# Moving the FFN's closing residual add from the vector engine to an accumulating DMA issued by GpSimd, with its completion counts, stores and row statistics

A Trainium2 kernel in raw Bass, reviewed for correctness before it was run.

## The reference

~~~python
import numpy as np
import jax
import jax.numpy as jnp
def _softmax(x, axis=-1):
    return jax.nn.softmax(x, axis=axis)
def _gelu(x):
    return jax.nn.gelu(x, approximate=True)
def _silu(x):
    return jax.nn.silu(x)
def _sigmoid(x):
    return jax.nn.sigmoid(x)
def _layernorm(x, axis=-1, eps=1e-05):
    m = jnp.mean(x, axis=axis, keepdims=True)
    v = jnp.var(x, axis=axis, keepdims=True)
    return (x - m) / jnp.sqrt(v + eps)
def _scatter_add(tgt, idx, src, axis=0):
    return tgt.at[idx].add(src)
def _segment_sum(src, seg, n):
    return jax.ops.segment_sum(src, seg, n)
kernel_name = 'mk_macaron_d1_jaxref_r4_f77b80'
def setup_inputs(seed: int=0):
    np.random.seed(seed)
    _w = jnp.asarray
    def _L0_attn_setup():
        import jax, jax.numpy as jnp
        import numpy as np
        B, S, D = (4, 512, 256)
        KD, VD = (256, 256)
        key = jax.random.key(seed)
        ks = jax.random.split(key, 9)
        sc_in = 1.0 / np.sqrt(D)
        sc_v = 1.0 / np.sqrt(VD)
        return {'x': jax.random.normal(ks[0], (B, S, D), dtype=jnp.float32), 'Wq': jax.random.normal(ks[1], (KD, D), dtype=jnp.float32) * sc_in, 'bq': jax.random.normal(ks[2], (KD,), dtype=jnp.float32) * 0.01, 'Wk': jax.random.normal(ks[3], (KD, D), dtype=jnp.float32) * sc_in, 'bk': jax.random.normal(ks[4], (KD,), dtype=jnp.float32) * 0.01, 'Wv': jax.random.normal(ks[5], (VD, D), dtype=jnp.float32) * sc_in, 'bv': jax.random.normal(ks[6], (VD,), dtype=jnp.float32) * 0.01, 'Wo': jax.random.normal(ks[7], (D, VD), dtype=jnp.float32) * sc_v, 'bo': jax.random.normal(ks[8], (D,), dtype=jnp.float32) * 0.01}
    _L0_attn_in = _L0_attn_setup()
    def _L0_ffn_setup():
        import jax, jax.numpy as jnp
        import numpy as np
        B, S, D = (4, 512, 256)
        P = 9
        DM = D // 4
        EPS = 1e-05
        def _mix(x, mix_kernel):
            xp = jnp.pad(x, ((0, 0), (1, 1), (0, 0)))
            return mix_kernel[0] * xp[:, :-2] + mix_kernel[1] * xp[:, 1:-1] + mix_kernel[2] * xp[:, 2:]
        def _layernorm(h, gamma, beta):
            mu = jnp.mean(h, axis=-1, keepdims=True)
            var = jnp.var(h, axis=-1, keepdims=True)
            return (h - mu) * jax.lax.rsqrt(var + EPS) * gamma + beta
        key = jax.random.key(seed)
        ks = jax.random.split(key, 12)
        sc_in = 1.0 / np.sqrt(D)
        sc_mid = 1.0 / np.sqrt(DM)
        return {'x': jax.random.normal(ks[0], (B, S, D), dtype=jnp.float32), 'mix_kernel': jax.random.normal(ks[1], (3, D), dtype=jnp.float32) * 0.5, 'W1': jax.random.normal(ks[2], (P, D, DM), dtype=jnp.float32) * sc_in, 'b1': jnp.zeros((P, DM), dtype=jnp.float32), 'W2': jax.random.normal(ks[3], (P, DM, D), dtype=jnp.float32) * sc_mid, 'b2': jnp.zeros((P, D), dtype=jnp.float32), 'Wo1': jax.random.normal(ks[4], (D, DM), dtype=jnp.float32) * sc_in, 'bo1': jnp.zeros((DM,), dtype=jnp.float32), 'Wo2': jax.random.normal(ks[5], (DM, P), dtype=jnp.float32) * sc_mid, 'bo2': jnp.zeros((P,), dtype=jnp.float32), 'gamma': jnp.ones((D,), dtype=jnp.float32), 'beta': jnp.zeros((D,), dtype=jnp.float32)}
    _L0_ffn_in = _L0_ffn_setup()
    _d = {'L0_attn_x': _L0_attn_in['x'], 'L0_attn_Wq': _L0_attn_in['Wq'], 'L0_attn_bq': _L0_attn_in['bq'], 'L0_attn_Wk': _L0_attn_in['Wk'], 'L0_attn_bk': _L0_attn_in['bk'], 'L0_attn_Wv': _L0_attn_in['Wv'], 'L0_attn_bv': _L0_attn_in['bv'], 'L0_attn_Wo': _L0_attn_in['Wo'], 'L0_attn_bo': _L0_attn_in['bo'], 'L0_ffn_mix_kernel': _L0_ffn_in['mix_kernel'], 'L0_ffn_W1': _L0_ffn_in['W1'], 'L0_ffn_b1': _L0_ffn_in['b1'], 'L0_ffn_W2': _L0_ffn_in['W2'], 'L0_ffn_b2': _L0_ffn_in['b2'], 'L0_ffn_Wo1': _L0_ffn_in['Wo1'], 'L0_ffn_bo1': _L0_ffn_in['bo1'], 'L0_ffn_Wo2': _L0_ffn_in['Wo2'], 'L0_ffn_bo2': _L0_ffn_in['bo2'], 'L0_ffn_gamma': _L0_ffn_in['gamma'], 'L0_ffn_beta': _L0_ffn_in['beta']}
    _x0 = _d['L0_attn_x']
    _d['L0_attn_x'] = jax.random.normal(jax.random.fold_in(jax.random.key(seed), 1), (2, 4096, 256), dtype=_x0.dtype)
    del _x0
    return _d
def reference(L0_attn_x, L0_attn_Wq, L0_attn_bq, L0_attn_Wk, L0_attn_bk, L0_attn_Wv, L0_attn_bv, L0_attn_Wo, L0_attn_bo, L0_ffn_mix_kernel, L0_ffn_W1, L0_ffn_b1, L0_ffn_W2, L0_ffn_b2, L0_ffn_Wo1, L0_ffn_bo1, L0_ffn_Wo2, L0_ffn_bo2, L0_ffn_gamma, L0_ffn_beta):
    def _L0_attn_ref(x, Wq, bq, Wk, bk, Wv, bv, Wo, bo):
        import jax, jax.numpy as jnp
        import numpy as np
        B, S, D = (4, 512, 256)
        KD, VD = (256, 256)
        q = jnp.einsum('bsd,kd->bsk', x, Wq) + bq
        k = jnp.einsum('bsd,kd->bsk', x, Wk) + bk
        v = jnp.einsum('bsd,vd->bsv', x, Wv) + bv
        scores = jnp.einsum('bqk,bsk->bqs', q, k) / jnp.sqrt(jnp.float32(KD))
        sign_mask = jnp.sign(scores)
        sign_mask = sign_mask + (sign_mask == 0).astype(jnp.float32)
        seq = scores.shape[-1]
        causal = jnp.tril(jnp.ones((seq, seq), dtype=bool))
        masked = jnp.where(causal, scores * sign_mask, -jnp.inf)
        weights = jax.nn.softmax(masked, axis=2)
        out = jnp.einsum('bqs,bsv->bqv', weights, v)
        return jnp.einsum('bqv,dv->bqd', out, Wo) + bo
    def _L0_ffn_ref(x, mix_kernel, W1, b1, W2, b2, Wo1, bo1, Wo2, bo2, gamma, beta):
        import jax, jax.numpy as jnp
        import numpy as np
        B, S, D = (4, 512, 256)
        P = 9
        DM = D // 4
        EPS = 1e-05
        def _mix(x, mix_kernel):
            xp = jnp.pad(x, ((0, 0), (1, 1), (0, 0)))
            return mix_kernel[0] * xp[:, :-2] + mix_kernel[1] * xp[:, 1:-1] + mix_kernel[2] * xp[:, 2:]
        def _layernorm(h, gamma, beta):
            mu = jnp.mean(h, axis=-1, keepdims=True)
            var = jnp.var(h, axis=-1, keepdims=True)
            return (h - mu) * jax.lax.rsqrt(var + EPS) * gamma + beta
        x_mixed = _mix(x, mix_kernel)
        h = jnp.einsum('bsd,pdm->bspm', x_mixed, W1) + b1
        stacked_paths = jnp.einsum('bspm,pmd->bspd', h, W2) + b2
        scores = jnp.tanh(x_mixed @ Wo1 + bo1) @ Wo2 + bo2
        idx = jnp.argmax(scores, axis=-1)
        weights = jax.nn.one_hot(idx, P, dtype=stacked_paths.dtype)
        collapsed = jnp.einsum('bspd,bsp->bsd', stacked_paths, weights)
        return _layernorm(x + collapsed, gamma, beta)
    x = L0_attn_x
    x = x + 0.5 * _L0_ffn_ref(_layernorm(x, axis=-1), L0_ffn_mix_kernel, L0_ffn_W1, L0_ffn_b1, L0_ffn_W2, L0_ffn_b2, L0_ffn_Wo1, L0_ffn_bo1, L0_ffn_Wo2, L0_ffn_bo2, L0_ffn_gamma, L0_ffn_beta)
    x = x + _L0_attn_ref(_layernorm(x, axis=-1), L0_attn_Wq, L0_attn_bq, L0_attn_Wk, L0_attn_bk, L0_attn_Wv, L0_attn_bv, L0_attn_Wo, L0_attn_bo)
    x = x + 0.5 * _L0_ffn_ref(_layernorm(x, axis=-1), L0_ffn_mix_kernel, L0_ffn_W1, L0_ffn_b1, L0_ffn_W2, L0_ffn_b2, L0_ffn_Wo1, L0_ffn_bo1, L0_ffn_Wo2, L0_ffn_bo2, L0_ffn_gamma, L0_ffn_beta)
    return x
_drawn_inputs = setup_inputs
def setup_inputs(seed=0):
    import zlib
    import numpy as np
    out = dict(_drawn_inputs(seed))
    spreads = {'L0_ffn_b1': (0.0, 0.1),
     'L0_ffn_b2': (0.0, 0.1),
     'L0_ffn_bo1': (0.0, 0.1),
     'L0_ffn_bo2': (0.0, 0.1),
     'L0_ffn_gamma': (1.0, 0.2),
     'L0_ffn_beta': (0.0, 0.1)}
    factors = {'L0_attn_bq': 47.499, 'L0_attn_bk': 30.766, 'L0_attn_bv': 2.688, 'L0_attn_bo': 3.399}
    for name, (base, spread) in spreads.items():
        noise = np.random.default_rng([zlib.crc32(name.encode()), seed]).standard_normal(out[name].shape)
        drawn = base * np.exp(spread * noise) if base else spread * noise
        out[name] = jnp.asarray(drawn.astype(out[name].dtype))
    for name, factor in factors.items():
        out[name] = (out[name] * factor).astype(out[name].dtype)
    return out
~~~

## The kernel before

This version passed the check below.

Parts that the change does not touch are left out, as marked.

~~~python
import concourse.bass as bass
from concourse import mybir
from contextlib import ExitStack
F32 = mybir.dt.float32
F16 = mybir.dt.float16
BF16 = mybir.dt.bfloat16
ALU = mybir.AluOpType
ACT = mybir.ActivationFunctionType
AX = mybir.AxisListType
P = 128
B, S, D = 2, 4096, 256
NP, DM = 9, 64
DC = D // P
TT = 512
SUB = TT // P
NTT = B * S // TT
NT = S // TT
HC = (DM + NP * DM) // P
EPS = 1e-5
XS = 64.0
WS = 64.0
QS = 32.0
BETA = 1.0 / 16
US = 2.0 ** -19
P_LOG = 8.317766166719343
MASKED = -1e30
SETS = 7
EARLY = 5
RING = 10
STATS, ROWS, MIX, ROUTE, HIDDEN = 6, 5, 3, 2, 1
FIRST = ROUTE + 1
GROUPS = ((0, 2), (2, 2), (4, 1))
GROUP_OF = (0, 0, 1, 1, 2)
LAST = HC - 1
XBUF = 3
MASK_LOADS = 3
def macaron(nc, x, Wq, bq, Wk, bk, Wv, bv, Wo, bo, mix, W1, b1, W2, b2, Wo1, bo1, Wo2, bo2,
            gamma, beta, out):
    x1 = nc.dram_tensor("x1_scratch", (B, S, D), F32, kind="Internal").ap()
    x2 = nc.dram_tensor("x2_scratch", (B, S, D), F32, kind="Internal").ap()
    oh_d = nc.dram_tensor("oh_scratch", (2, NP, TT), F16, kind="Internal").ap()
# ... lines 42 to 45 left out
    with ctx:
        def sb(name, shape, dt=F32):
            return ctx.enter_context(nc.sbuf_tensor(name, shape, dt))
        def sem(name):
            return ctx.enter_context(nc.semaphore(name))
# ... lines 51 to 65 left out
        NTC = S + 2
# ... lines 67 to 75 left out
        X_AT = RING * SUB * TT - NT * SUB * D
        assert f1.at <= X_AT
        X = R1[:, X_AT:]
        N = R3[:, :]
# ... lines 80 to 150 left out
        PS = ctx.enter_context(nc.psum_tensor("PS", [P, 8, TT], F32))
        H_BANKS = 3
# ... lines 153 to 156 left out
        waited = sem("waited")
        weights_in, w2_in, w2_cleared = sem("weights_in"), sem("w2_in"), sem("w2_cleared")
        attention_weights_in = sem("attention_weights_in")
        pool_const, fold_step, folded, woT_psum = sem("pool_const"), sem("fold_step"), sem("folded"), sem("woT_psum")
        fold_sums_done, wqk_hi_done, fold_done = sem("fold_sums_done"), sem("wqk_hi_done"), sem("fold_done")
        woT_done, wqk_psum, wvo_psum = sem("woT_done"), sem("wqk_psum"), sem("wvo_psum")
        x_in = [sem(f"x_in{i}") for i in range(NT)]
        kmix_ready, w1_step, w2_step = sem("kmix_ready"), sem("w1_step"), sem("w2_step")
        w1_ready, w2_ready = sem("w1_ready"), sem("w2_ready")
        n_stat, n_var, n_eps, n_rstd, n_neg, n_shift, n_done = (
            sem("n_" + s) for s in ("stat", "var", "eps", "rstd", "neg", "shift", "done"))
        a_stat, a_var, a_eps, a_rstd, a_neg, a_part, a_shift, a_done = (
            sem("a_" + s) for s in ("stat", "var", "eps", "rstd", "neg", "part", "shift", "done"))
        nT_psum, nT_done, edges_set = sem("nT_psum"), sem("nT_done"), sem("edges_set")
        xa_done, mix_part, mix_done = sem("xa_done"), sem("mix_part"), sem("mix_done")
        xhi_done, xlo_done = sem("xhi_done"), sem("xlo_done")
        h0_psum, h_psum, hb_done, tanh_done = sem("h0_psum"), sem("h_psum"), sem("hb_done"), sem("tanh_done")
        route_psum, route_step, oh_done = sem("route_psum"), sem("route_step"), sem("oh_done")
        ohT_psum, ohT_done, oh_stored, mask_in = sem("ohT_psum"), sem("ohT_done"), sem("oh_stored"), [sem("mask_in0"), sem("mask_in1")]
        hm_done, hhi_done, hlo_done = sem("hm_done"), sem("hhi_done"), sem("hlo_done")
        o_psum, y_done, sq_done, r_eps, r_rstd = (sem("o_psum"), sem("y_done"), sem("sq_done"), sem("r_eps"),
                                                  sem("r_rstd"))
        scaled_done, xb_done, x1_done, stored = sem("scaled_done"), sem("xb_done"), sem("x1_done"), sem("stored")
        a_hi, a_lo, aT_psum, aT_hi, aT_lo = sem("a_hi"), sem("a_lo"), sem("aT_psum"), sem("aT_hi"), sem("aT_lo")
        q_psum, q_hi_done, spare_free = sem("q_psum"), sem("q_hi_done"), [sem("spare_free0"), sem("spare_free1")]
        s_psum, abs_done, tri_done, max_done = sem("s_psum"), sem("abs_done"), sem("tri_done"), sem("max_done")
        maxT_psum, maxrow_psum = sem("maxT_psum"), sem("maxrow_psum")
        sub_done, exp_done, phi_done, plo_done = sem("sub_done"), sem("exp_done"), sem("phi_done"), sem("plo_done")
        u_hi_done, wvo_step = sem("u_hi_done"), sem("wvo_step")
        pv_done, u_done, out_psum, rden_done = sem("pv_done"), sem("u_done"), sem("out_psum"), sem("rden_done")
        a_in = sem("a_in")
        f_in = [sem(f"f_in{i}") for i in range(EARLY)]
        f_stat, f_var, f_eps, f_rstd, f_neg, f_shift, f_scaled = (
            sem("f_" + s) for s in ("stat", "var", "eps", "rstd", "neg", "shift", "scaled"))
        a_rows = [sem(f"a_rows{i}") for i in range(EARLY)]
        xr_in, x2_done, x2_stored = sem("xr_in"), sem("x2_done"), sem("x2_stored")
        x2_sums, x1_sums = sem("x2_sums"), sem("x1_sums")
        block = ctx.enter_context(nc.Block())
        W1_LOADS, W2_LOADS, ATTENTION_LOADS = 10, 5, 8
        POOL_CONSTS = NP + 6
        def wait_apart(eng, semaphore, value):
            eng.wait_ge(semaphore, value)
            eng.sem_inc(waited, 1)
        BLOCKS = SUB * NT * (NT + 1) // 2
        def within(eng, value, largest):
            if isinstance(value, int):
                return value
# ... lines 204 to 212 left out
        SPARE = 2 * NT
        def has_next(j, n):
            return not isinstance(j, int) or j + n < NT
        KEYS = 3
        def has_keys(j):
            return not isinstance(j, int) or EARLY <= j + KEYS < NT
        def key_bank(t):
            return 4 if t % 2 == 0 else 0
        SPARE_BANK = 6
# ... lines 222 to 226 left out
        def has_o(j):
            return not isinstance(j, int) or j >= 1
        def is_int(j, value):
            return isinstance(j, int) and j == value
# ... lines 231 to 238 left out
        AHEAD_KEYS = 3
        LATE_BANK = 4
        last_banks = PS[:, 4:6, :]
        AHEAD_ROWS = 2
# ... lines 243 to 249 left out
        def over_pairs(eng, j, pair):
# ... lines 251 to 253 left out
            if is_int(j, NT - 1):
                for m in range(1, j - 1):
                    pair(m)
            elif not is_int(j, 2):
                with eng.Fori(1, j - 1) as m:
                    pair(m)
        def use(ph, t):
            return ph * NTT + t
        def on(t):
            return 0 <= t < NTT
        def rows_on(ph, t):
            return on(t) and not (ph == 1 and t < AHEAD_ROWS)
        def mix_on(ph, t):
            return on(t) and not (ph == 1 and t == 0)
        def x_rows(t):
            return cols(X, t % NT * SUB * D, SUB * D)
        def n_rows(t):
            return cols(N, t % NT * SUB * D, SUB * D)
        def loads(ph, t):
            return (ph * (NTT // NT) + t // NT + 1) - (1 if ph == 1 and t % NT < EARLY else 0)
        def early(ph, t):
            return ph == 1 and t < EARLY
        def rows_set(ph, t):
            return FIRST_SET + t if early(ph, t) else t % 2
        def counted(ph, t):
            return ph * (NTT - EARLY) + t
        def first_of(ph, t):
            k = t - (NTT - EARLY)
            return [k] if ph == 0 and 0 <= k < EARLY else []
        def out_banks(t):
            return ps_n if t == NTT - 1 else ps_o
        def turns():
            return range(-STATS, NTT + 1)
        FIRST_SET = 2
        assert FIRST_SET + EARLY == SETS
        FOLD = NTT - ROWS
        h_order = []
        for ph in range(2):
            for t in turns():
                h_order += [(use(ph, t + HIDDEN), c) for c in range(1, HC)] if on(t + HIDDEN) else []
                h_order += [(use(ph, t + FIRST), 0)] if on(t + FIRST) else []
        h_bank = {x: i % H_BANKS for i, x in enumerate(h_order)}
        h_before = {x: h_order[i - H_BANKS] if i >= H_BANKS else None for i, x in enumerate(h_order)}
        def chunk(a, t, c, n=1):
            return cols(a, (t % 2 * HC + c) * TT, n * TT)
        def whole(ph, c):
            return c == LAST
        def groups_before(ph, t):
            return use(ph, t) * (len(GROUPS) - 1)
        def masked_chunk(t, c, n=1):
            return cols(hm, (c + (t % 2 if c == LAST else 0)) * TT, n * TT)
        @block.sync
        def _(sp):
            def load(dst, src, landed, columns=False):
                sp.dma_start(dst, src, allow_slow_non_contiguous=columns).then_inc(landed, 16)
# ... lines 309 to 337 left out
                load(wo_s.rearrange("p (c d) -> p c d", c=DC), Wo.rearrange("(c p) d -> p c d", p=P), landed)
                load(bo_b[:, :], bo.partition_broadcast(P), landed)
            def ffn(ph, src, dst):
                def load_rows(t):
                    sp.dma_start(rows4(x_rows(t)), dram_tile(src, t)).then_inc(x_in[t % NT], 16)
                def spread(t):
                    g = use(ph, t)
                    there, m = oh_d[t % 2], chunk(mask, t, 0, HC).rearrange("p (c s) -> p c s", c=HC)
                    sp.wait_ge(ohT_done, g + 1)
                    if g >= 2:
                        sp.wait_ge(mask_in[g % 2], 16 * MASK_LOADS * (g // 2))
                    sp.dma_start(there, oh_t[:, :]).then_inc(oh_stored, 16)
                    if g >= 2:
                        sp.wait_ge(hm_done, HC * (g - 1))
                    sp.wait_ge(edges_set, 2 * ph + 1)
                    sp.wait_ge(oh_stored, 16 * (g + 1))
                    sp.dma_start(m[DM:P, :, :], there[0::2, :].unsqueeze(0).to_broadcast([DM, HC, TT]))\
                        .then_inc(mask_in[g % 2], 16)
                    sp.dma_start(m[0:DM, 1:, :], there[1::2, :].unsqueeze(0).to_broadcast([DM, HC - 1, TT]))\
                        .then_inc(mask_in[g % 2], 16)
                    sp.dma_start(m[0:NP, 0, :], there).then_inc(mask_in[g % 2], 16)
                def store(t):
                    g = use(ph, t)
                    sp.wait_ge(x1_done, g + 1)
                    if g >= 1:
                        sp.wait_ge(stored, 16 * g)
                    sp.dma_start(dram_tile(dst, t), rows4(n_rows(t))).then_inc(stored, 16)
                for t in range(NT) if ph == 0 else ():
                    load_rows(t)
                    if t == 2:
                        load_weights()
                for t in turns():
                    if on(t + ROUTE):
                        spread(t + ROUTE)
                    if ph == 0 and t == 1:
                        load_attention_weights()
                    if on(t - 1):
                        store(t - 1)
                        if ph == 1 and t == 1:
                            sp.wait_ge(x2_stored, 16 * NTT + 1)
                        if on(t - 1 + NT):
                            load_rows(t - 1 + NT)
                        elif ph == 0 and t - 1 + NT - NTT < EARLY:
                            load_first(x1_t, 0, [t - 1 + NT - NTT])
            def load_first(src, i, tiles):
                for t in tiles:
                    sp.dma_start(rows4(rows_in[t]), dram_tile(src, i + t)).then_inc(f_in[t], 16)
            def attention(b):
# ... lines 386 to 424 left out
                if b == B - 1:
                    sp.wait_ge(pv_done, blocks(sp, b, NT - 1, 2) + SUB)
                    for t in range(EARLY, NT):
                        sp.dma_start(rows4(x_rows(t)), dram_tile(x2_t, t)).then_inc(x_in[t % NT], 16)
                store(NT - 1)
            sp.sem_inc(x2_stored, 1)
# ... lines 431 to 436 left out
        def _(pool):
            g = nc.gpsimd
            g.memset(th[DM:DM + 1, :], 1.0).then_inc(pool_const, 1)
            pool.wait_ge(pool_const, 1)
            g.memset(ident[:, :], 0.0).then_inc(pool_const, 1)
            g.memset(tri[:, :], 0.0).then_inc(pool_const, 1)
            g.memset(half[:, :], -0.5).then_inc(pool_const, 1)
            for e in range(NP):
                g.memset(prio[:, :, e:e + 1], float(NP - e)).then_inc(pool_const, 1)
            pool.wait_ge(pool_const, NP + 4)
            g.affine_select(out=ident[:, :], in_=ident[:, :], compare_op=ALU.not_equal, fill=1.0,
                            base=0, pattern=[[-1, P]], channel_multiplier=1).then_inc(pool_const, 1)
            g.affine_select(out=tri[:, :], in_=tri[:, :], compare_op=ALU.is_ge, fill=MASKED,
                            base=0, pattern=[[1, P]], channel_multiplier=-1).then_inc(pool_const, 1)
            def inverse_root(var_ready, eps_done, rstd_done, i, value, scale=1.0):
                wait_apart(pool, var_ready, value)
                g.tensor_scalar(veps[:, i, :], mv[:, i, :, 1], scale ** -2, EPS * scale ** -2, ALU.mult, ALU.add)\
                    .then_inc(eps_done, 1)
                pool.wait_ge(eps_done, value)
                g.tensor_tensor(rstd[:, i, :], veps[:, i, :], half[:, :], ALU.pow).then_inc(rstd_done, 1)
            def norm_scale(value, i, sems, scale=1.0):
                var_ready, eps_done, rstd_done, neg_done, shift_done = sems
                inverse_root(var_ready, eps_done, rstd_done, i, value, scale)
                g.tensor_scalar(neg[:, i, :], mv[:, i, :, 0], -1.0, None, ALU.mult).then_inc(neg_done, 1)
                wait_apart(pool, neg_done, value)
                pool.wait_ge(rstd_done, value)
                g.tensor_tensor(shift[:, i, :], neg[:, i, :], rstd[:, i, :], ALU.mult).then_inc(shift_done, 1)
            def ffn(ph):
                def result_scale(t):
                    k = use(ph, t)
                    pool.wait_ge(sq_done, k + 1)
                    g.tensor_scalar(y_var[:, :], y_sq[:, :], 1.0 / D, EPS, ALU.mult, ALU.add).then_inc(r_eps, 1)
                    pool.wait_ge(r_eps, k + 1)
                    if k >= 1:
                        pool.wait_ge(scaled_done, k)
                    g.tensor_tensor(y_rstd[:, :], y_var[:, :], half[:, :], ALU.pow).then_inc(r_rstd, 1)
                def residual(t):
                    k = use(ph, t)
                    if ph == 0 and t == 0:
                        pool.wait_ge(w2_ready, 1)
                    pool.wait_ge(n_done, k + 1)
                    if t < NTT - 1:
                        pool.wait_ge(hm_done, HC * (k + 1) + 1)
                    g.tensor_tensor(rows4(x_rows(t)), rows4(x_rows(t)),
                                    beta_b[:, :].unsqueeze(1).to_broadcast([P, SUB, D]), ALU.add).then_inc(xb_done, 1)
                def turn(t):
                    if on(t - 1):
                        result_scale(t - 1)
                    if on(t):
                        residual(t)
                    if on(t + STATS) and not early(ph, t + STATS):
                        k = use(ph, t + STATS)
                        if k >= 2:
                            pool.wait_ge(n_done, k - 1)
                        norm_scale(counted(ph, t + STATS) + 1, rows_set(ph, t + STATS),
                                   (n_var, n_eps, n_rstd, n_neg, n_shift))
                    elif first_of(ph, t):
                        first_scales(0, first_of(ph, t))
                for t in turns():
                    turn(t)
            def attention(b):
                def key_scale(t, i):
                    if t > EARLY:
                        pool.wait_ge(a_done, b * (NT - EARLY) + t - EARLY)
                    value = b * (NT - EARLY) + t - EARLY + 1
                    norm_scale(value, i, (a_var, a_eps, a_rstd, a_neg, a_part), scale=XS)
                    wait_apart(pool, a_part, value)
                    g.tensor_scalar(shift[:, i, :], shift[:, i, :], XS * BETA, None, ALU.add).then_inc(a_shift, 1)
                def key_low(t):
                    pool.wait_ge(a_hi, b * NT + t + 1)
                    g.tensor_tensor(cols(KV_lo, t * SUB * D, SUB * D), rows_in[t], cols(KV_hi, t * SUB * D, SUB * D),
                                    ALU.subtract).then_inc(a_lo, 1)
                if b == 0:
                    pool.wait_ge(x1_done, NTT)
                for t in range(EARLY):
                    key_low(t)
                for t in range(EARLY, NT):
                    key_scale(t, FIRST_SET)
                    key_low(t)
                pool.wait_ge(a_done, (b + 1) * (NT - EARLY))
                first_scales(b + 1, range(EARLY))
            def first_scales(n, tiles):
                for t in tiles:
                    value, i = n * EARLY + t + 1, FIRST_SET + t
                    norm_scale(value, i, (f_var, f_eps, f_rstd, f_neg, f_shift))
                    g.tensor_scalar(key_rstd[:, t, :], rstd[:, i, :], XS, None, ALU.mult)
                    wait_apart(pool, f_shift, value)
                    g.tensor_scalar(key_shift[:, t, :], shift[:, i, :], XS, XS * BETA, ALU.mult, ALU.add)\
                        .then_inc(f_scaled, 1)
            ffn(0)
            for b in range(B):
                attention(b)
            ffn(1)
        @block.vector
        def _(dve):
            v = nc.vector
            v.memset(w2_s[:, 0:D], 0.0).then_inc(w2_cleared, 1)
# ... lines 534 to 546 left out
            def prepare_second():
                w2h, w2l = (w[:, :, :].rearrange("p a b -> p (a b)") for w in (w2_hi, w2_lo))
                dve.wait_ge(w2_in, 16 * W2_LOADS)
                v.tensor_reduce(w2_mean[:, :], w2_s.rearrange("p (c d) -> p c d", c=HC), AX.X, ALU.add)\
                    .then_inc(w2_step, 1)
                v.tensor_scalar(gamma_b[:, :], gamma_b[:, :], 0.5, None, ALU.mult)
# ... lines 553 to 556 left out
                for c in range(HC):
                    ins = v.tensor_scalar(cols(w2_s, c * D, D), cols(w2_s, c * D, D), w2_mean[:, c:c + 1], None, ALU.add)
                ins.then_inc(w2_step, 1)
                dve.wait_ge(w2_step, 3)
# ... lines 561 to 565 left out
            def fold_offsets():
# ... lines 567 to 573 left out
                v.scalar_tensor_tensor(out=off_s[:, 0:3 * DC], in0=off_s[:, 0:3 * DC], scalar=-1.0 / D,
                                       in1=bqkv_s[:, 0:3 * DC], op0=ALU.mult, op1=ALU.add).then_inc(fold_step, 1)
            def fold_products():
                dve.wait_ge(wqk_hi_done, 1)
# ... lines 578 to 582 left out
                for c in range(DC):
                    ins = v.scalar_tensor_tensor(out=wvo_f[:, c, :], in0=bo_b[:, :], scalar=1.0 / (D * BETA),
                                                 in1=PS[:, 6, c * D:(c + 1) * D], op0=ALU.mult, op1=ALU.add)
                ins.then_inc(wvo_step, 1)
                dve.wait_ge(wvo_step, 1)
# ... lines 588 to 623 left out
            def mixed_before(ph, t, c):
                dve.wait_ge(xa_done, DC * use(ph, t) + c + 1)
                v.scalar_tensor_tensor(out=cols(xm, c * TT, TT), in0=cols(nT, c * NTC + t % NT * TT, TT),
                                       scalar=kmix[:, c, 0:1], in1=cols(xm, c * TT, TT), op0=ALU.mult, op1=ALU.add)\
                    .then_inc(mix_part, 1)
            def mixed_behind(ph, t, c):
# ... lines 630 to 632 left out
                v.scalar_tensor_tensor(out=cols(xm, c * TT, TT), in0=cols(nT, c * NTC + t % NT * TT + 2, TT),
                                       scalar=kmix[:, c, 2:3], in1=cols(xm, c * TT, TT), op0=ALU.mult, op1=ALU.add)\
                    .then_inc(mix_done, 1)
            def mixed_low(ph, t):
# ... lines 637 to 646 left out
            def ffn(ph):
# ... lines 648 to 651 left out
                def input_sum(t, u):
                    n = counted(ph, t)
                    if u == 0:
                        dve.wait_ge(x_in[t % NT], 16 * loads(ph, t))
                        if n >= 2:
                            dve.wait_ge(n_shift, n - 1)
                    ins = v.bn_stats(st[:, rows_set(ph, t), u, :], cols(x_rows(t), u * D, D))
                    if u == SUB - 1:
                        ins.then_inc(n_stat, 1)
                def input_moments(t):
                    n = counted(ph, t)
                    if ph == 0:
                        row_moments(rows_set(ph, t), n_stat, n_var, n + 1)
                        return
                    dve.wait_ge(x2_sums, SUB * NTT)
                    dve.wait_ge(n_shift, n - 1)
                    for u in range(SUB):
                        ins = v.bn_aggr(mv[:, rows_set(ph, t), u, :], sums_at(t, u))
                    ins.then_inc(n_var, 1)
                def result(t):
                    dve.wait_ge(o_psum, use(ph, t) + 1)
                    v.scalar_tensor_tensor(out=n_rows(t), in0=out_banks(t).rearrange("p a b -> p (a b)"),
                                           scalar=1.0 / (XS * WS), in1=n_rows(t), op0=ALU.mult, op1=ALU.add)\
                        .then_inc(y_done, 1)
                def result_scaled(t):
                    dve.wait_ge(r_rstd, use(ph, t) + 1)
                    for u in range(SUB):
                        at = cols(n_rows(t), u * D, D)
                        ins = v.scalar_tensor_tensor(out=at, in0=at, scalar=y_rstd[:, u:u + 1], in1=gamma_b[:, :],
                                                     op0=ALU.mult, op1=ALU.mult)
                    ins.then_inc(scaled_done, 1)
                def result_added(t):
                    dve.wait_ge(xb_done, use(ph, t) + 1)
                    dve.wait_ge(scaled_done, use(ph, t) + 1)
                    v.tensor_tensor(n_rows(t), n_rows(t), x_rows(t), ALU.add).then_inc(x1_done, 1)
                def added_sums(t):
                    dve.wait_ge(x1_done, t + 1)
                    for u in range(SUB):
                        ins = v.bn_stats(sums_at(t, u), cols(n_rows(t), u * D, D))
                    ins.then_inc(x1_sums, 1)
                def route(t, step):
                    k = 4 * use(ph, t)
                    if step == 0:
                        dve.wait_ge(route_psum, use(ph, t) + 1)
                        v.tensor_reduce(r_max[:, :], ps_route, AX.X, ALU.max).then_inc(route_step, 1)
                    if step == 1:
                        dve.wait_ge(route_step, k + 1)
                        v.tensor_tensor(r_eq[:, :, :], ps_route, r_max[:, :].unsqueeze(2).to_broadcast([P, SUB, NP]),
                                        ALU.is_equal).then_inc(route_step, 1)
                    if step == 2:
                        dve.wait_ge(route_step, k + 2)
                        v.tensor_tensor(r_pr[:, :, :], r_eq[:, :, :], prio[:, :, :], ALU.mult).then_inc(route_step, 1)
                    if step == 3:
                        dve.wait_ge(route_step, k + 3)
                        v.tensor_reduce(r_top[:, :], r_pr[:, :, :], AX.X, ALU.max).then_inc(route_step, 1)
                    if step == 4:
                        dve.wait_ge(route_step, k + 4)
                        v.tensor_tensor(oh[:, :, :], r_pr[:, :, :], r_top[:, :].unsqueeze(2).to_broadcast([P, SUB, NP]),
                                        ALU.is_equal).then_inc(oh_done, 1)
                def masked(t, c):
# ... lines 712 to 721 left out
                    else:
                        dve.wait_ge(h_psum, (HC - 1) * g + c)
                        v.scalar_tensor_tensor(out=at, in0=ps_h[:, h_bank[g, c], :], scalar=b1c[:, c:c + 1],
                                               in1=chunk(mask, t, c), op0=ALU.add, op1=ALU.mult).then_inc(hm_done, 1)
                def masked_low(t, i):
                    c, n = GROUPS[i]
# ... lines 728 to 730 left out
                def turn(t):
                    here, choice, mix, last = on(t + HIDDEN), on(t + ROUTE), mix_on(ph, t + MIX), on(t - 1)
                    rows = on(t + STATS) and not early(ph, t + STATS)
                    if ph == 0 and t == -MIX:
                        prepare_first()
                    if last:
                        result(t - 1)
                    if choice:
# ... lines 739 to 741 left out
                    if choice:
                        route(t + ROUTE, 1)
                    if mix:
                        mixed_before(ph, t + MIX, 1)
                    if choice:
                        route(t + ROUTE, 2)
                    if mix:
                        mixed_behind(ph, t + MIX, 0)
                    if choice:
                        route(t + ROUTE, 3)
                    if mix:
                        mixed_behind(ph, t + MIX, 1)
                    if choice:
                        route(t + ROUTE, 4)
                    if here:
                        masked(t + HIDDEN, 0)
                    if ph == 0 and t == FOLD + 3:
                        fold_products()
                    if here:
                        masked(t + HIDDEN, 1)
                    if ph == 0 and rows:
                        for u in range(SUB):
                            input_sum(t + STATS, u)
                    if here:
                        masked(t + HIDDEN, 2)
                        masked(t + HIDDEN, 3)
                    if mix:
                        mixed_low(ph, t + MIX)
                    if here:
                        masked_low(t + HIDDEN, 0)
                        masked(t + HIDDEN, 4)
                    if rows:
                        input_moments(t + STATS)
                    elif first_of(ph, t):
                        first_stats(first_of(ph, t))
                    if last:
                        result_scaled(t - 1)
                    if here:
                        masked_low(t + HIDDEN, 1)
                        if not whole(ph, LAST):
                            masked_low(t + HIDDEN, 2)
                    if last:
                        result_added(t - 1)
                        if ph == 0 and 0 <= t - 1 - NT < EARLY:
                            added_sums(t - 1)
                    if ph == 0 and t == -ROUTE:
                        prepare_second()
                    if ph == 0 and t == FOLD:
                        fold_offsets()
                for t in turns():
                    turn(t)
            def attention(b):
                s_last = b * NT - 1
                def key_stats(t, i):
                    n = b * (NT - EARLY) + t - EARLY
                    dve.wait_ge(a_in, 16 * n + 16)
                    if not isinstance(t, int) or t > EARLY:
                        dve.wait_ge(a_shift, n)
                    row_sums(rows_in[NT - 1], 0, i, a_stat)
                    row_moments(i, a_stat, a_var, n + 1)
                def key_row(t, u, b=b):
                    rows = rows_in[t]
                    if u == 0:
                        dve.wait_ge(f_scaled, b * EARLY + t + 1)
                        dve.wait_ge(f_in[t], 16 * (b + 1))
                    ins = v.tensor_scalar(cols(rows, u * D, D), cols(rows, u * D, D), key_rstd[:, t, u:u + 1],
                                          key_shift[:, t, u:u + 1], ALU.mult, ALU.add)
                    if u == SUB - 1:
                        ins.then_inc(a_rows[t], 1)
# ... lines 811 to 826 left out
                def score_max(j, m, i, diagonal, before, ring_m):
# ... lines 828 to 831 left out
                    if diagonal:
                        v.tensor_tensor(cols(ring, at, P), cols(ring, at, P), tri[:, :], ALU.add)\
                            .then_inc(tri_done, 1)
                        dve.wait_ge(tri_done, SUB * (b * NT + j) + i + 1)
# ... lines 836 to 855 left out
                def output(s, u, rows=xr):
# ... lines 857 to 862 left out
                    v.scalar_tensor_tensor(out=cols(rows, u * D, D), in0=banks[:, u % 2, 0:D],
                                           scalar=rden[:, u:u + 1], in1=cols(rows, u * D, D),
                                           op0=ALU.mult, op1=ALU.add).then_inc(x2_done, 1)
                def output_sums(s, u, rows):
                    dve.wait_ge(x2_done, SUB * s + u + 1)
# ... lines 868 to 901 left out
                def group(maxima, value, beside):
                    if value:
                        v_before, v_ring = blocks(dve, b, *value[:2]), ring_at(dve, *value[:2])
                    for i in range(SUB):
                        if value:
# ... lines 907 to 909 left out
                            if i >= 1:
                                p_low(i - 1, value[2], v_before)
                            elif not is_int(value[1], 0):
                                p_low(SUB - 1, False, v_before - SUB)
                        for maximum in maxima[i] if maxima else []:
# ... lines 915 to 919 left out
                def step(j):
                    s = b * NT + j
                    late = not isinstance(j, int) or j >= 2
                    if has_keys(j):
                        key_stats(j + KEYS, FIRST_SET)
# ... lines 925 to 932 left out
                    def last_pair(i):
                        if last_step(j):
                            following(NT - 2, i)
                        if has_next(j, 2):
                            if is_int(j, 1) and i in (2, 3):
                                q_low(j + 2, i - 2)
                            if not is_int(j, 1) and i < DC:
                                q_low(j + 2, i)
                        if has_keys(j) and i == 3:
                            keyT_low(j + KEYS, 0, SPARE_BANK)
                    def diagonal(i):
                        if last_step(j):
                            following(NT - 1, i)
                        if has_keys(j) and i == 0:
                            keyT_low(j + KEYS, 1, SPARE_BANK)
                        if has_o(j) and not is_int(j, NT - 1) and i >= 1:
                            output(s - 1, i - 1)
                    def first_pair(i):
# ... lines 951 to 962 left out
                    def pair(m):
                        if not more:
                            maxima = []
                        elif is_int(m, 0):
# ... lines 967 to 1022 left out
        def _(act):
# ... lines 1024 to 1026 left out
            def normalised(ph, t):
# ... lines 1028 to 1031 left out
                else:
                    act.wait_ge(n_shift, counted(ph, t) + 1)
                if ph == 1 and not early(ph, t):
                    act.wait_ge(x_in[t % NT], 16 * loads(ph, t))
                if t >= NT:
# ... lines 1037 to 1039 left out
                for u in range(SUB):
                    ins = a.activation(cols(n_rows(t), u * D, D), cols(x_rows(t), u * D, D), ACT.Identity,
                                       bias=shift[:, i, u:u + 1], scale=rstd[:, i, u:u + 1])
                ins.then_inc(n_done, 1)
# ... lines 1044 to 1060 left out
            def ffn(ph):
# ... lines 1062 to 1086 left out
                def squares(t):
# ... lines 1088 to 1091 left out
                    for u in range(SUB):
                        ins = a.activation(cols(square, u * D, D), cols(n_rows(t), u * D, D), ACT.Square, accum_out=y_sq[:, u:u + 1])
                    ins.then_inc(sq_done, 1)
                def fold_sums():
# ... lines 1096 to 1121 left out
                def turn(t):
                    here, choice, mix, last = on(t + HIDDEN), on(t + ROUTE), mix_on(ph, t + MIX), on(t - 1)
                    if ph == 0 and t == -MIX:
                        act.wait_ge(kmix_ready, 1)
# ... lines 1126 to 1129 left out
                    if mix:
                        middle(ph, t + MIX)
                    if last:
                        squares(t - 1)
                    if rows_on(ph, t + ROWS):
# ... lines 1135 to 1139 left out
                    if here:
                        masked_high(t + HIDDEN, 0)
                        masked_high(t + HIDDEN, 1)
                        if not whole(ph, LAST):
                            masked_high(t + HIDDEN, 2)
                    if rows_on(ph, t + ROWS):
# ... lines 1146 to 1333 left out
        def _(pe):
            t_ = nc.tensor
            def split_product(dst, pairs, start, stop, skip=False):
                last = 3 * len(pairs) - 1
                n = 0
                for (w_h, w_l), (x_h, x_l) in pairs:
                    for w, xx in ((w_h, x_h), (w_h, x_l), (w_l, x_h)):
                        ins = t_.matmul(dst, w, xx, start=start and n == 0, stop=stop and n == last,
                                        skip_group_check=skip)
                        n += 1
# ... lines 1344 to 1372 left out
            def transposed(ph, t):
# ... lines 1374 to 1377 left out
                for c in range(DC):
                    ins = transpose_rows(ps_n[:, c, :], n_rows(t), c)
                ins.then_inc(nT_psum, 1)
            def hidden(ph, t, c):
# ... lines 1382 to 1394 left out
            def ffn(ph):
# ... lines 1396 to 1432 left out
                def turn(t):
                    here, second, choose = on(t), on(t + HIDDEN), on(t + ROUTE)
                    if ph == 0 and t == 0:
                        pe.wait_ge(w2_ready, 1)
# ... lines 1437 to 1470 left out
            def attention(b):
# ... lines 1472 to 1553 left out
                def step(j):
                    s = b * NT + j
                    k = b * SPARE + spare(j)
                    if is_int(j, 0) and b >= 1:
                        pe.wait_ge(x2_done, SUB * s)
                    if has_o(j) and not is_int(j, 1):
                        pe.wait_ge(x2_done, SUB * s - SUB - 1)
                    pe.wait_ge(spare_free[0], k + 1)
# ... lines 1562 to 1565 left out
                    def max_row_back():
                        if has_o(j) and not is_int(j, 1):
                            pe.wait_ge(x2_done, SUB * s - SUB)
                        pe.wait_ge(spare_free[0], k + 2)
# ... lines 1570 to 1587 left out
                    def last_pair(i):
# ... lines 1589 to 1592 left out
                        if has_keys(j) and i < DC:
                            pe.wait_ge(spare_free[i], k + 2 + int(has_next(j, 2)))
                            keys(j + KEYS, i, SPARE_BANK)
                        if i == SUB - 1 and not is_int(j, NT - 1):
                            if has_keys(j):
                                pe.wait_ge(aT_lo, DC * (b * NT + j + KEYS) + DC + 1)
                            output(s - 1, k + 1 + int(has_next(j, 2)), 0)
                    def diagonal(i):
                        if last_step(j):
                            following(NT - 1, i)
                        if has_o(j) and i < SUB - 1 and not is_int(j, NT - 1):
                            if has_keys(j) and i == 0:
                                keys_wait(j + KEYS)
# ... lines 1606 to 1669 left out
_INS = ["L0_attn_x", "L0_attn_Wq", "L0_attn_bq", "L0_attn_Wk", "L0_attn_bk", "L0_attn_Wv", "L0_attn_bv", "L0_attn_Wo",
        "L0_attn_bo", "L0_ffn_mix_kernel", "L0_ffn_W1", "L0_ffn_b1", "L0_ffn_W2", "L0_ffn_b2", "L0_ffn_Wo1",
        "L0_ffn_bo1", "L0_ffn_Wo2", "L0_ffn_bo2", "L0_ffn_gamma", "L0_ffn_beta"]
def kernel(**inputs):
# ... lines 1674 to 1678 left out
    for name in _INS:
        a = _np.ascontiguousarray(inputs[name])
        arrays[f"in_{name}"] = a
        args.append(nc.dram_tensor(f"in_{name}", a.shape, mybir.dt.from_np(a.dtype), kind="ExternalInput").ap())
    out = nc.dram_tensor("out_0", (B, S, D), F32, kind="ExternalOutput").ap()
# ... lines 1684 to 1687 left out
~~~

## The change

The last step of each FFN tile, adding the residual rows to the scaled LayerNorm result, is taken off the busy vector queue. GpSimd issues a DMA that accumulates `x_rows(t)` into `n_rows(t)` in SBUF, and `x1_done` now counts 16 per tile. The very last tile of the second FFN stays on the vector engine under its own semaphore `last_added`, so that the tail does not pay DMA latency. The statistics of the five stored tiles that attention reuses move one turn later, so that the vector engine does not stall on the DMA.

~~~diff
--- before.py
+++ after.py
@@ -176,8 +176,9 @@
         hm_done, hhi_done, hlo_done = sem("hm_done"), sem("hhi_done"), sem("hlo_done")
         o_psum, y_done, sq_done, r_eps, r_rstd = (sem("o_psum"), sem("y_done"), sem("sq_done"), sem("r_eps"),
                                                   sem("r_rstd"))
         scaled_done, xb_done, x1_done, stored = sem("scaled_done"), sem("xb_done"), sem("x1_done"), sem("stored")
+        last_added = sem("last_added")
         a_hi, a_lo, aT_psum, aT_hi, aT_lo = sem("a_hi"), sem("a_lo"), sem("aT_psum"), sem("aT_hi"), sem("aT_lo")
         q_psum, q_hi_done, spare_free = sem("q_psum"), sem("q_hi_done"), [sem("spare_free0"), sem("spare_free1")]
         s_psum, abs_done, tri_done, max_done = sem("s_psum"), sem("abs_done"), sem("tri_done"), sem("max_done")
         maxT_psum, maxrow_psum = sem("maxT_psum"), sem("maxrow_psum")
@@ -281,8 +282,10 @@
             k = t - (NTT - EARLY)
             return [k] if ph == 0 and 0 <= k < EARLY else []
         def out_banks(t):
             return ps_n if t == NTT - 1 else ps_o
+        def by_vector(ph, t):
+            return ph == 1 and t == NTT - 1
         def turns():
             return range(-STATS, NTT + 1)
         FIRST_SET = 2
         assert FIRST_SET + EARLY == SETS
@@ -357,9 +360,12 @@
                         .then_inc(mask_in[g % 2], 16)
                     sp.dma_start(m[0:NP, 0, :], there).then_inc(mask_in[g % 2], 16)
                 def store(t):
                     g = use(ph, t)
-                    sp.wait_ge(x1_done, g + 1)
+                    if by_vector(ph, t):
+                        sp.wait_ge(last_added, 1)
+                    else:
+                        sp.wait_ge(x1_done, 16 * (g + 1))
                     if g >= 1:
                         sp.wait_ge(stored, 16 * g)
                     sp.dma_start(dram_tile(dst, t), rows4(n_rows(t))).then_inc(stored, 16)
                 for t in range(NT) if ph == 0 else ():
@@ -478,8 +484,13 @@
                     if t < NTT - 1:
                         pool.wait_ge(hm_done, HC * (k + 1) + 1)
                     g.tensor_tensor(rows4(x_rows(t)), rows4(x_rows(t)),
                                     beta_b[:, :].unsqueeze(1).to_broadcast([P, SUB, D]), ALU.add).then_inc(xb_done, 1)
+                def residual_added(t):
+                    k = use(ph, t)
+                    pool.wait_ge(scaled_done, k + 1)
+                    pool.wait_ge(xb_done, k + 1)
+                    g.dma_start(n_rows(t), x_rows(t), accum_op=ALU.add).then_inc(x1_done, 16)
                 def turn(t):
                     if on(t - 1):
                         result_scale(t - 1)
                     if on(t):
@@ -491,8 +502,10 @@
                         norm_scale(counted(ph, t + STATS) + 1, rows_set(ph, t + STATS),
                                    (n_var, n_eps, n_rstd, n_neg, n_shift))
                     elif first_of(ph, t):
                         first_scales(0, first_of(ph, t))
+                    if on(t - 1) and not by_vector(ph, t - 1):
+                        residual_added(t - 1)
                 for t in turns():
                     turn(t)
             def attention(b):
                 def key_scale(t, i):
@@ -506,9 +519,9 @@
                     pool.wait_ge(a_hi, b * NT + t + 1)
                     g.tensor_tensor(cols(KV_lo, t * SUB * D, SUB * D), rows_in[t], cols(KV_hi, t * SUB * D, SUB * D),
                                     ALU.subtract).then_inc(a_lo, 1)
                 if b == 0:
-                    pool.wait_ge(x1_done, NTT)
+                    pool.wait_ge(x1_done, 16 * NTT)
                 for t in range(EARLY):
                     key_low(t)
                 for t in range(EARLY, NT):
                     key_scale(t, FIRST_SET)
@@ -682,11 +695,11 @@
                     ins.then_inc(scaled_done, 1)
                 def result_added(t):
                     dve.wait_ge(xb_done, use(ph, t) + 1)
                     dve.wait_ge(scaled_done, use(ph, t) + 1)
-                    v.tensor_tensor(n_rows(t), n_rows(t), x_rows(t), ALU.add).then_inc(x1_done, 1)
+                    v.tensor_tensor(n_rows(t), n_rows(t), x_rows(t), ALU.add).then_inc(last_added, 1)
                 def added_sums(t):
-                    dve.wait_ge(x1_done, t + 1)
+                    dve.wait_ge(x1_done, 16 * (t + 1))
                     for u in range(SUB):
                         ins = v.bn_stats(sums_at(t, u), cols(n_rows(t), u * D, D))
                     ins.then_inc(x1_sums, 1)
                 def route(t, step):
@@ -761,8 +774,10 @@
                         masked(t + HIDDEN, 1)
                     if ph == 0 and rows:
                         for u in range(SUB):
                             input_sum(t + STATS, u)
+                    if ph == 0 and 0 <= t - 2 - NT < EARLY:
+                        added_sums(t - 2)
                     if here:
                         masked(t + HIDDEN, 2)
                         masked(t + HIDDEN, 3)
                     if mix:
@@ -779,12 +794,10 @@
                     if here:
                         masked_low(t + HIDDEN, 1)
                         if not whole(ph, LAST):
                             masked_low(t + HIDDEN, 2)
-                    if last:
+                    if last and by_vector(ph, t - 1):
                         result_added(t - 1)
-                        if ph == 0 and 0 <= t - 1 - NT < EARLY:
-                            added_sums(t - 1)
                     if ph == 0 and t == -ROUTE:
                         prepare_second()
                     if ph == 0 and t == FOLD:
                         fold_offsets()
~~~

## The check

The check is the build for the chip, then a run in the instruction-level simulator with its race detector on. The run must end, and the outputs must be finite and agree with the reference within bounds. The ways it can end:

A. it passes
B. a data race: two accesses to the same memory (SBUF, PSUM or DRAM) that nothing orders, a PSUM bank conflict among them
C. a semaphore race: a wait that different increments can meet, or an increment or clear that is not ordered with a wait and can change what the wait sees
D. deadlock or hang: instructions wait on each other for ever, whether the build finds the cycle, the simulator stops, or the run times out
E. NaN or inf turns up in an output or on the way
F. wrong values: finite, but they differ from the reference by more than the check allows
G. a read of memory that was never written or still holds another tile's data, or an access out of bounds
H. the build refuses the kernel: no space, an operand or instruction that the hardware rules do not allow, or a check of the builder such as low-precision accumulation
I. the chip stops the program with an error

## The review, before the run

**Operands of the new DMA.** It reads and writes `n_rows(t)` and reads `x_rows(t)`. Both are [128, 1024] fp32 slices of SBUF. `pool.wait_ge(scaled_done, k + 1)` covers the vector write and `pool.wait_ge(xb_done, k + 1)` covers GpSimd's own beta add. Accumulating from the GpSimd queue is the permitted path, and no cast is involved. One fp32 add replaces another, so the numerics do not move.

**Consumers.** `store(t)` waits for 16·(g+1), and the next load into the same `x_rows` slot follows that store on SP. `added_sums(t)` waits for 16·(t+1). Attention waits for `16 * NTT` = 256, which is exactly the sum over phase 0. In phase 1 the DMA tiles are g = 16..30, and g = 31 uses `last_added`. The totals agree.

**Deadlock.** GpSimd turn t ends by waiting for `result_scaled(t-1)` in vector turn t. Vector work before that point needs only GpSimd work placed earlier in turn t (`result_scale`) or in earlier turns. `added_sums(t-2)` in vector turn t needs a DMA issued at the end of GpSimd turn t-1, which needs vector turn t-1. No cycle is found.

**Moved statistics.** `0 <= t - 2 - NT < EARLY` gives t = 10..14 and tiles 8..12, the same five tiles as before. Their N slots are not rewritten in phase 0.

**Later reuse of the rows.** The loads in SP's `attention` follow `store(15)`, and `key_low` follows GpSimd's 256 wait. Writers that leaned on the vector engine's program order after `result_added` cannot all be seen, so a small data-race risk remains.

**`x1_done` itself.** Its increments used to come from one in-order engine. They now come from DMAs that each deliver 16 separate increments. The Trainium skill's "DMA: Bandwidth & Descriptors" warns that two DMAs in flight on one semaphore can fill each other's count. A wait for 16·(g+1) is therefore sound only if DMA g+1 cannot be issued before DMA g completes. `residual_added` has no wait on `x1_done`, so the order must come from elsewhere.

- Phase 0, k = 1..8: vector turn k+1 runs `input_sum(k+7)` before `result_scaled(k)`. That tile's load was issued by SP after `store(k-1)` had waited for 16·k. Ordered.
- Phase 0, k = 9..13: `added_sums(k-1)` in vector turn k+1 waits for 16·k before `result_scaled(k)`. Ordered.
- Phase 0, k = 14 and 15: no `input_sum` or `added_sums` remains. `first_stats([4])` in turn 15 reaches back only to `store(12)`. DMA 14 is not ordered after DMA 13, nor DMA 15 after DMA 14.
- Phase 1: `input_sum` is phase 0 only, and `input_moments` waits on `x2_sums`. `normalised(k+6)` in ACT turn k+1 depends on SP turn k-1, hence on `store(k-2)`. `spread(k+2)` in SP turn k precedes `store(k-1)`. Both reach DMA k-2 at best, so DMA k and DMA k-1 may be in flight together for nearly every pair.

With numbers: `store(13)` waits for 224. Tiles 0..12 supply 208. The last 16 may be any mix of increments from DMA 13 and DMA 14, so the store may read `n_rows(13)` before its add has landed.

The old code shows the needed discipline. `store` has `if g >= 1: sp.wait_ge(stored, 16 * g)`, and `spread` waits on `mask_in` before re-arming it. The new DMA lacks the equivalent `pool.wait_ge(x1_done, 16 * k)`. In simulated time the earlier DMA probably finishes long before the next, so values would come out right, but the ordering is unproved and the race detector is on.

The place of least trust is `residual_added` and the single `x1_done` behind it.

A 0.27, B 0.08, C 0.57, D 0.02, E 0.01, F 0.01, G 0.01, H 0.02, I 0.01

Forecast: C.

## The result

The version failed with a semaphore race.

~~~text
SemaphoreRace: Pool (I-1071) increments semaphore 173:x1_done from 224 to 240 and is not ordered after SP (I-278)'s wait for it >= 224, which can be met by Pool (I-1047) (incremented it to 224) and also by this update: on hardware the wait may pass after either.
~~~

## The repair

A later version passed the same check. Against the failing version:

~~~diff
--- before.py
+++ after.py
@@ -483,18 +483,20 @@
                     pool.wait_ge(n_done, k + 1)
                     if t < NTT - 1:
                         pool.wait_ge(hm_done, HC * (k + 1) + 1)
                     g.tensor_tensor(rows4(x_rows(t)), rows4(x_rows(t)),
                                     beta_b[:, :].unsqueeze(1).to_broadcast([P, SUB, D]), ALU.add).then_inc(xb_done, 1)
                 def residual_added(t):
                     k = use(ph, t)
                     pool.wait_ge(scaled_done, k + 1)
                     pool.wait_ge(xb_done, k + 1)
+                    if k >= 1:
+                        pool.wait_ge(x1_done, 16 * k)
                     g.dma_start(n_rows(t), x_rows(t), accum_op=ALU.add).then_inc(x1_done, 16)
                 def turn(t):
                     if on(t - 1):
                         result_scale(t - 1)
                     if on(t):
                         residual(t)
                     if on(t + STATS) and not early(ph, t + STATS):
                         k = use(ph, t + STATS)
                         if k >= 2:
~~~

## Why

The fault is in `residual_added`. Its DMA, `g.dma_start(n_rows(t), x_rows(t), accum_op=ALU.add).then_inc(x1_done, 16)`, has only the waits on `scaled_done` and `xb_done` before it in that function. Neither wait by itself says that the previous tile's DMA has landed. `store` on SP now waits for `16 * (g + 1)` on that same semaphore.

Count the message out. `x1_done` rises by 16 per tile, so the increment to 224 = 16·14 belongs to tile 13. The increment from 224 to 240 belongs to tile 14. Among the printed SP lines, only `store` with g = 13 waits for 224. The tool says that this wait can be met by tile 13's update and also by tile 14's, because nothing proves the second comes after the first.

The pair 13 and 14 is where the accidental ordering of phase 0 runs out, with NT = 8, NTT = 16 and EARLY = 5.

- For k = 1 to 8, `input_sum` of tile k+7 stands before `result_scaled(k)` in the vector engine's turn k+1. That tile was loaded after `store(k-1)` had waited for 16·k.
- For k = 9 to 13, `added_sums(k-1)` stands before `result_scaled(k)` in turn k+1 and itself waits for 16·k. It runs only while `0 <= t - 2 - NT < EARLY`, that is in turns 10 to 14.
- For k = 14 the turn is 15, where 15 − 2 − 8 = 5 fails the test. No `input_sum` is left either. `first_stats` of early tile 4 leads back, through its load, to `store(12)`, which waits for only 208.

So tile 14's DMA may be in flight together with tile 13's. Tiles 0 to 12 give 208, and the last 16 can be a mix of the two.

Before the change the increments came from `v.tensor_tensor(...)` on the vector engine, one per tile, and that version passed.

The repair adds `if k >= 1:` and `pool.wait_ge(x1_done, 16 * k)` ahead of the DMA. GpSimd now issues tile k's DMA only when all the earlier ones are complete, so at most one DMA is in flight on `x1_done`. The rise from 16·k to 16·(k+1) can come from tile k alone. The increment to 240 therefore follows the one to 224, and the SP wait has one meaning. This cures the fault rather than silencing the check: SP's wait is unchanged, but tile 14's engines can no longer fill tile 13's count.

The repair contains nothing else. `last_added`, `by_vector`, the 256 wait before attention and the moved `added_sums` stay as they were and did not cause the fault. The moved `added_sums` even supplied the ordering for k = 9 to 13.

The evidence does not settle how many other pairs would have been reported. The code suggests that tiles 14 and 15, and many neighbouring pairs in phase 1, had the same gap. The message names only one pair, and some waits are in lines left out.

## On a chip

It could do harm: `store` could send `n_rows(13)` to DRAM before every part of its add had landed. This rests on the Trainium skill's "DMA: Bandwidth & Descriptors", which reports stale partitions seen on trn2 when two DMAs in flight share one semaphore. Whether this kernel's timing would ever bring the two DMAs close enough is not run.

## The review in hindsight

The forecast was right, and the pair and the numbers match the message. The deciding step was the question "A wait for 16·(g+1) is therefore sound only if DMA g+1 cannot be issued before DMA g completes", followed by a search for whatever might order the two, tile by tile.

That search separated the pairs held in order by `input_sum` and `added_sums` from the first free pair, "DMA 14 is not ordered after DMA 13". It gave the sum for `store(13)`: a wait for 224 with 208 supplied by tiles 0 to 12. It also named the missing line, `pool.wait_ge(x1_done, 16 * k)`, which is the repair.

The phase 1 claims, that nearly every pair may be in flight together, were reasoned from the code and are neither confirmed nor refuted by the run. The totals and the deadlock argument agree with the repaired version passing.

## What to carry to other kernels

When an operation moves from a compute engine to a DMA, look again at every wait on its completion semaphore: a threshold per item is sound only if the next DMA on that semaphore cannot start before the last one has completed. Either order the issue after the earlier DMA's completion, for example by a wait for the earlier count before issuing, or give each DMA in flight its own semaphore. Check the first and last trips separately, because ordering that comes by accident from neighbouring work can stop when that work runs out, as it did here after tile 13.
